# A change to a kernel

A Trainium2 kernel in raw Bass. Each change is traced through the code before it is run; then its result is given, and at the end why.

## The inputs

From the reference program:

~~~python
kernel_name = 'mk_xattn_seq_d1_seqx_r8_61e8bb'
~~~

The reference program's inputs, by name, type and shape:

~~~text
x: float32 [8, 256, 256]
ctx_2048: float32 [8, 1601, 256]
mask_BxS2_bf1: bool [8, 1601]
L0_xattn_ln1_w: float32 [256]
L0_xattn_ln1_b: float32 [256]
L0_xattn_q_w: float32 [256, 256]
L0_xattn_q_b: float32 [256]
L0_xattn_k_w: float32 [256, 256]
L0_xattn_k_b: float32 [256]
L0_xattn_v_w: float32 [256, 256]
L0_xattn_v_b: float32 [256]
L0_xattn_cproj_w: float32 [256, 256]
L0_xattn_cproj_b: float32 [256]
L0_xattn_ln2_w: float32 [256]
L0_xattn_ln2_b: float32 [256]
L0_xattn_fc_w: float32 [256, 1024]
L0_xattn_fc_b: float32 [1024]
L0_xattn_proj_w: float32 [1024, 256]
L0_xattn_proj_b: float32 [256]
~~~

## The kernel

This version passes the check below. Parts that the changes do not touch are left out, as marked.

~~~python
from contextlib import ExitStack
import numpy as np
import concourse.bass as bass
from concourse import mybir
F32 = mybir.dt.float32
F32R = mybir.dt.float32r
BF16 = mybir.dt.bfloat16
U8 = mybir.dt.uint8
I32 = mybir.dt.int32
ALU = mybir.AluOpType
ACT = mybir.ActivationFunctionType
AX = mybir.AxisListType
P = 128
B, LQ, LK, D = 8, 256, 1601, 256
H, HD = 16, 16
INNER = 4 * D
KC = D // P
TOK = B * LQ // P
QT = LQ // P
KT = -(-LK // P)
KP = KT * P
TAIL = LK - (KT - 1) * P
HG = 4
SLOTS = H // HG
HM = P // HD
VW = HD + 1
NT = [3, 3, 3, 4]
CH = len(NT)
T0 = [sum(NT[:c]) for c in range(CH)]
NK = [min(LK, (T0[c] + NT[c]) * P) - T0[c] * P for c in range(CH)]
NKE = [n + n % 2 for n in NK]
NKM = max(NKE)
QSTACK = ((0, 3), (3, 2), (5, 1))
ROWS = 6 * HD
MASKROW, MAXROW = ROWS, ROWS + 1
KROWS = ROWS + 4
SCALE = 1.0 / float(np.sqrt(HD))
EPS = 1e-5
MASKED = 1e30
LARGE = 1e30
TG = 512
NTG = B * LQ // TG
TT = TG // P
NI = INNER // P
QG = HG * LQ
PBUF = 4
LAG = 2
MAXSTEPS = [1, 3, 5, 7]
OPENSTEPS = [5, 6, 7, 9]
class Section:
    pass
BLOCKKEYS = [[(q * 256, q, 0, 256) for q in range(QT)]]
ALLKEYS = [[(0, q, k, min(401, LK - k))] for q in range(QT) for k in range(0, LK, 401)]
def build(nc, x, ctx_t, mask, w_kv, w_qc, fc, pj, cols, rows, ident, out):
    stack = ExitStack()
    with stack:
        def sb(name, shape, dt, where=stack):
            return where.enter_context(nc.sbuf_tensor(name, shape, dt))
        def sem(name):
            return stack.enter_context(nc.semaphore(name))
        k_scr = nc.dram_tensor("k_scr", [B, 2, 3, P, KP], BF16).ap()
        v_scr = nc.dram_tensor("v_scr", [B, SLOTS, P, KT * HG * VW], F32).ap()
        q_scr = nc.dram_tensor("q_scr", [B, 2, 3, P, LQ], BF16).ap()
        mask_scr = nc.dram_tensor("mask_scr", [B, LK], BF16).ap()
        some_scr = nc.dram_tensor("some_scr", [1, B], F32).ap()
        S = stack.enter_context(nc.psum_tensor("S", [P, 4, 512], F32))
        O = stack.enter_context(nc.psum_tensor("O", [P, 2, 512], F32))
        MB = stack.enter_context(nc.psum_tensor("MB", [P, 512], F32))
        XB = stack.enter_context(nc.psum_tensor("XB", [P, 512], F32))
        idn = sb("idn", [P, P], F32)
        xs = sb("xs", [P, TOK, D], F32)
# ... lines 72 to 75 left out
        hid = sb("hid", [P, TOK, D], F32)
# ... lines 77 to 80 left out
        rows_s = sb("rows_s", [P, 3, D], F32)
        w_qc_s = sb("w_qc_s", [P, 2, KC, D], F32)
        some = sb("some", [P, B], F32)
        ln1_w, ln1_b, ln2_w, ln2_b = (cols_s[:, 2 * i:2 * i + 2] for i in range(4))
        bq_s, bk_s, fcb_s = cols_s[:, 8:10], cols_s[:, 10:12], cols_s[:, 12:20]
        bv_s, bc_s, pjb_s = (rows_s[:, i, :] for i in range(3))
        mid = ExitStack()
# ... lines 88 to 90 left out
        early = ExitStack()
        w_raw = sb("w_raw", [P, 2, KC, D], F32, early)
        w_hi = sb("w_hi", [P, 2, KC, D], F32R, early)
        w_lo = sb("w_lo", [P, 2, KC, D], F32R, early)
        cT = sb("cT", [P, CH, KC, NKM], F32, early)
        c_hi = sb("c_hi", [P, 2, KC, NKM], F32R, early)
        c_lo = sb("c_lo", [P, 2, KC, NKM], F32R, early)
        kpart = sb("kpart", [P, 2, 2, 3, NKM], BF16, early)
        kres = sb("kres", [P, 2, NKM], F32, early)
        vst = sb("vst", [P, 2, SLOTS, max(NT), HG * VW], F32, early)
        ones = sb("ones", [3, KP], BF16, early)
        mk_u = sb("mk_u", [B, LK], U8, early)
        mk_f = sb("mk_f", [B, LK], F32, early)
        mk_b = sb("mk_b", [B, LK], BF16, early)
        some_b = sb("some_b", [B, 2], F32, early)
        xst = sb("xst", [P, QT, 6], F32, early)
# ... lines 107 to 112 left out
        xn = hid[:, 0:QT, :]
        xT = hid[:, QT:2 * QT, :]
        late = ExitStack()
        fc_raw = sb("fc_raw", [P, KC, INNER], F32, late)
        pj_raw = sb("pj_raw", [P, NI, D], F32, late)
        fc_hi = sb("fc_hi", [P, KC, INNER], F32R, late)
        fc_lo = sb("fc_lo", [P, KC, INNER], F32R, late)
        pj_hi = sb("pj_hi", [P, NI, D], F32R, late)
        pj_lo = sb("pj_lo", [P, NI, D], F32R, late)
        pr = sb("pr", [P, PBUF, QG], F32, late)
        mxp = sb("mxp", [P, QT, HG, 4], F32, late)
        mx = sb("mx", [P, 2, QT, HG], F32, late)
        mres = sb("mres", [HG, LQ], F32, late)
        mrow = sb("mrow", [HG, 2, 3, LQ], BF16, late)
        osb = sb("osb", [P, 2, LQ], F32, late)
        rec = sb("rec", [P, QT, HG], F32, late)
        att = sb("att", [P, QT, D], F32, late)
        attT = sb("attT", [P, KC, LQ], F32, late)
        late.close()
        yn = fc_raw[:].rearrange("p k (a d) -> p (k a) d", d=D).rearrange("p (a t) d -> p a t d", a=2)
        yT = pj_raw[:].rearrange("p (a k u) d -> p a k (u d)", a=2, k=KC)
# ... lines 134 to 139 left out
        g_lo = sb("g_lo", [P, NI, TG], F32R, last)
        ob = sb("ob", [P, 2, D], F32, last)
        last.close()
        cols_in, rows_in, wkv_in, wqc_in, idn_in, x_in, mask_in = map(
            sem, ("cols_in", "rows_in", "wkv_in", "wqc_in", "idn_in", "x_in", "mask_in"))
        ctx_in = [sem(f"ctx_in{c}") for c in range(CH)]
        k_out = [sem(f"k_out{i}") for i in range(2)]
        v_out = [sem(f"v_out{i}") for i in range(2)]
        q_out = sem("q_out")
        out_done = [sem(f"out_done{i}") for i in range(2)]
        mask_out, some_out, some_in, ones_in, mlpw_in = map(
            sem, ("mask_out", "some_out", "some_in", "ones_in", "mlpw_in"))
        pads_set, w_split, mask_steps = map(sem, ("pads_set", "w_split", "mask_steps"))
        hi_done, lo_done = sem("hi_done"), sem("lo_done")
        k_ready, kh_done, kres_done, km_done, kl_done = map(
            sem, ("k_ready", "kh_done", "kres_done", "km_done", "kl_done"))
        v_ready, v_done = sem("v_ready"), sem("v_done")
# ... lines 157 to 161 left out
        o_zeroed = sem("o_zeroed")
# ... lines 163 to 166 left out
            sem, ("fc_ready", "g_done", "ghi_done", "glo_done", "pj_ready", "ob_half", "ob_done"))
        KRES0 = 4
        V0 = 4
        VR0 = NT[-1] + 1
        KL0 = OUT0 = 1
        QF0 = 1
        EXP0 = 2
        O0 = 2
        ONE = 1
# ... lines 176 to 199 left out
        XU = SLOTS + 2
        LNVAR = 2 * QT + 1
        LNSTEPS = LNVAR + 5
        HEAD = TOK - QT
        first = section("first", BLOCKKEYS)
        whole = section("whole", ALLKEYS)
# ... lines 206 to 209 left out
        def v_bank(kt):
            return (O[:, 0, :], O[:, 1, :], MB[:, :], XB[:, :])[kt % 4]
        @block.sync
        def _(sp):
            def load_ctx(b, c):
                sp.dma_start(cT[:, c, :, 0:NK[c]], ctx_t[bass.ds(b, 1), :, :, T0[c] * P:T0[c] * P + NK[c]]
                             .rearrange("o k p t -> p (o k) t")).then_inc(ctx_in[c], 16)
            def store_kv(b, c):
                i, t, n = c % 2, T0[c] * P, NK[c]
                sp.wait_ge(kl_done, KL0 + 2 * (CH * b + c + 1))
                for mt in range(2):
                    sp.dma_start(k_scr[bass.ds(b, 1), mt, :, :, t:t + n].rearrange("o r p t -> p (o r) t"),
                                 kpart[:, i, mt, :, 0:n]).then_inc(k_out[i], 16)
                sp.wait_ge(v_done, V0 + KT * b + T0[c] + NT[c])
                sp.dma_start(v_scr[bass.ds(b, 1), :, :, T0[c] * HG * VW:(T0[c] + NT[c]) * HG * VW]
                             .rearrange("o s p w -> p (o s) w"),
                             vst[:, i, :, 0:NT[c], :].rearrange("p s t w -> p s (t w)")).then_inc(v_out[i], 16)
# ... lines 227 to 230 left out
            for s_ in (first, whole):
                for s in range(SLOTS):
                    sp.sem_inc(s_.mrow_in[s], ONE)
            sp.dma_start(w_raw[:], w_kv).then_inc(wkv_in, 16)
            for c in range(CH):
                load_ctx(0, c)
            sp.dma_start(w_qc_s[:], w_qc).then_inc(wqc_in, 16)
            sp.wait_ge(mask_steps, 4)
            sp.dma_start(mask_scr, mk_b[:]).then_inc(mask_out, 16)
# ... lines 240 to 244 left out
                         ones[:].unsqueeze(1).broadcast_to([3, H, KP])).then_inc(ones_in, 16)
            sp.dma_start(qst[MASKROW:MASKROW + 1, :, :, :].rearrange("p s h t -> p (s h) t"),
                         ones[0:1, 0:LQ].unsqueeze(1).broadcast_to([1, H, LQ])).then_inc(ones_in, 16)
            def store_q(b):
                for mt in range(2):
                    sp.wait_ge(ql_done, 2 * b + mt + 1)
                    sp.dma_start(q_scr[bass.ds(b, 1), mt].rearrange("o r p q -> p (o r) q"),
                                 qpart[:, mt, :, :]).then_inc(q_out, 16)
            with sp.Fori(0, B - 1) as b:
                for c in range(CH):
                    sp.wait_ge(lo_done, CH * b + c + 1)
                    load_ctx(b + 1, c)
                    store_kv(b, c)
                store_q(b)
            def fill_kv(s_, b, s):
                rows_of = k_scr[bass.ds(b, 1), s // 2].rearrange("o r (d h) t -> (o r d) h t", h=HM)[
                    :, HG * (s % 2):HG * (s % 2) + HG, 0:LK]
                for r0, parts in ((0, 3), (3 * HD, 2), (5 * HD, 1)):
                    sp.dma_start(kst[r0:r0 + parts * HD, s, :, 0:LK], rows_of[0:parts * HD]
                                 ).then_inc(s_.slot_in[s], 16)
                sp.dma_start(kst[MASKROW:MASKROW + 1, s, :, 0:LK],
                             mask_scr[bass.ds(b, 1), :].unsqueeze(1).broadcast_to([1, HG, LK])
                             ).then_inc(s_.slot_in[s], 16)
                sp.dma_start(vsl[:, s, :, :].rearrange("p t w -> p (t w)"),
                             v_scr[bass.ds(b, 1), s].rearrange("o p w -> (o p) w")).then_inc(s_.slot_in[s], 16)
            def fill_q(s_, b, s):
                for part, (g0, ng) in enumerate(QSTACK):
                    sp.dma_start(qst[g0 * HD:(g0 + ng) * HD, s, :, :].rearrange("p h q -> p (h q)"),
                                 q_scr[bass.ds(b, 1), s // 2, part].rearrange("o (d h) q -> o d (h q)", h=HM)[
                                     :, :, QG * (s % 2):QG * (s % 2) + QG].broadcast_to([ng, HD, QG])
                                 ).then_inc(s_.slot_in[s], 16)
            for i in range(2):
                sp.wait_ge(k_out[i], OUT0 + 16 * 2 * (B - 1) * CH // 2)
                sp.wait_ge(v_out[i], OUT0 + 16 * (B - 1) * CH // 2)
            sp.wait_ge(q_out, OUT0 + 16 * 2 * (B - 1))
            sp.wait_ge(mask_out, 16)
            sp.wait_ge(ones_in, 32)
            for c in range(CH):
                store_kv(B - 1, c)
                if c < SLOTS - 1:
                    fill_kv(first, 0, c)
                    fill_q(first, 0, c)
            store_q(B - 1)
            for i in range(2):
                sp.wait_ge(k_out[i], OUT0 + 16 * 2 * B * CH // 2)
                sp.wait_ge(v_out[i], OUT0 + 16 * B * CH // 2)
            sp.wait_ge(q_out, OUT0 + 16 * 2 * B)
            def send_rows(s_, b, s):
                sp.wait_ge(s_.mrow_done, SLOTS * b + s + 1)
                for part in range(3):
                    r = MAXROW + part
                    sp.dma_start(qst[r:r + 1, s, :, :], mrow[:, s % 2, part, :]).then_inc(s_.mrow_in[s], 16)
            def attention(s_, b, start, final):
                for s in range(SLOTS):
                    if s == 0 or not final:
                        sp.wait_ge(s_.o_ready, ONE + SLOTS * b + s)
                        fill_kv(s_, b if s == 0 else b + 1, (s + 3) % SLOTS)
                        fill_q(s_, b if s == 0 else b + 1, (s + 3) % SLOTS)
                    if start and s == 0:
                        send_rows(s_, b, 1)
                    if s < 2 or not final:
                        send_rows(s_, b if s < 2 else b + 1, (s + 2) % SLOTS)
            send_rows(first, 0, 0)
            attention(first, 0, True, False)
            sp.dma_start(fc_raw[:], fc).then_inc(mlpw_in, 16)
            sp.dma_start(pj_raw[:], pj).then_inc(mlpw_in, 16)
            with sp.Fori(1, B - 1) as b:
# ... lines 312 to 324 left out
            for i in range(2):
                sp.wait_ge(out_done[i], 16 * TOK // 2)
        @block.gpsimd
        def _(pool):
            nc.gpsimd.memset(ones[:], 1.0).then_inc(pads_set, 1)
            nc.gpsimd.memset(cT[:, CH - 1, :, NK[-1]:NKM], 0.0).then_inc(pads_set, 1)
            nc.gpsimd.memset(vst[:], 1.0).then_inc(pads_set, 1)
            pool.wait_ge(pads_set, 3)
            nc.gpsimd.memset(vst[64:P, 1, :, NT[-1] - 1, :], 0.0).then_inc(pads_set, 1)
            pool.wait_ge(pads_set, 4)
            nc.gpsimd.memset(kst[:, :, :, LK:KP], 0.0).then_inc(pads_set, 1)
            pool.wait_ge(pads_set, 5)
            nc.gpsimd.memset(vst[64:TAIL, 1, :, NT[-1] - 1, :], 1.0).then_inc(pads_set, 1)
            with pool.Fori(0, B) as b:
                for c in range(CH):
                    pool.wait_ge(hi_done, CH * b + c + 1)
                    i, n = c % 2, NKE[c]
                    nc.gpsimd.tensor_tensor(c_lo[:, i, :, 0:n], cT[:, c, :, 0:n], c_hi[:, i, :, 0:n].bitcast(F32),
                                            ALU.subtract).then_inc(lo_done, 1)
            pool.wait_ge(rows_in, 16)
            pool.wait_ge(xn_done, B)
            nc.gpsimd.tensor_tensor(xs[:], xs[:], bc_s.unsqueeze(1).broadcast_to([P, TOK, D]),
                                    ALU.add).then_inc(xb_done, 1)
            pool.wait_ge(mlpw_in, 32)
            nc.gpsimd.tensor_copy(fc_hi[:], fc_raw[:]).then_inc(mlpw_hi, 1)
            nc.gpsimd.tensor_copy(pj_hi[:], pj_raw[:]).then_inc(mlpw_hi, 1)
            pool.wait_ge(mlpw_hi, 2)
            nc.gpsimd.tensor_tensor(fc_lo[:], fc_raw[:], fc_hi[:].bitcast(F32), ALU.subtract).then_inc(mlpw_lo, 1)
            nc.gpsimd.tensor_tensor(pj_lo[:], pj_raw[:], pj_hi[:].bitcast(F32), ALU.subtract).then_inc(mlpw_lo, 1)
            for c in range(NTG):
                pool.wait_ge(yhi_done, c + 1)
                if c >= 2:
                    pool.wait_ge(fc_ready, NI * (c - 1))
                nc.gpsimd.tensor_tensor(y_lo[:, c % 2], yT[:, c % 2], y_hi[:, c % 2].bitcast(F32),
                                        ALU.subtract).then_inc(ylo_done, 1)
        @block.scalar
        def _(act):
            act.dma_start(mk_u[:], mask).then_inc(mask_in, 16)
            act.dma_start(cols_s[:], cols).then_inc(cols_in, 16)
            act.dma_start(rows_s[:], rows.partition_broadcast(P)).then_inc(rows_in, 16)
            act.dma_start(xs[:], x.rearrange("n p d -> p n d")).then_inc(x_in, 16)
            act.dma_start(idn[:], ident).then_inc(idn_in, 16)
            two_back = [T0[CH - 1] - KT, 0] + T0[1:CH - 1]
            def high(b, c):
                act.wait_ge(ctx_in[c], 16 * (b + 1))
                act.wait_ge(v_ready, VR0 + KT * b + two_back[c])
                nc.scalar.activation(c_hi[:, c % 2, :, 0:NKE[c]], cT[:, c, :, 0:NKE[c]], ACT.Copy
                                     ).then_inc(hi_done, 1)
            def k_parts(b, c):
                i, n = c % 2, NK[c]
                act.wait_ge(k_out[i], OUT0 + 16 * 2 * (2 * b + c // 2))
                for mt in range(2):
                    j = 2 * c + mt
                    act.wait_ge(k_ready, 2 * CH * b + j + 1)
                    nc.scalar.activation(kpart[:, i, mt, 0, 0:n], S[:, j % 4, 0:n], ACT.Identity,
                                         bias=bk_s[:, mt:mt + 1]).then_inc(kh_done, 1)
                if c == CH - 1:
                    x_t(b)
                for mt in range(2):
                    act.wait_ge(kres_done, KRES0 + 2 * (CH * b + c) + mt + 1)
                    nc.scalar.activation(kpart[:, i, mt, 1, 0:n], kres[:, mt, 0:n], ACT.Copy).then_inc(km_done, 1)
# ... lines 386 to 390 left out
            def q_parts(b):
                act.wait_ge(q_out, OUT0 + 16 * 2 * b)
                for mt in range(2):
                    act.wait_ge(qf_done, QF0 + 2 * b + mt + 1)
                    nc.scalar.activation(qpart[:, mt, 0, :], qf[:, mt, :], ACT.Copy).then_inc(qh_done, 1)
                for mt in range(2):
                    act.wait_ge(qres_done, 2 * b + mt + 1)
                    nc.scalar.activation(qpart[:, mt, 1, :], qres[:, mt, :], ACT.Copy).then_inc(qm_done, 1)
            def x_root(b):
                act.wait_ge(ln_steps, LNSTEPS * b + LNVAR)
                nc.scalar.activation(xrs[:, 1, :], xrs[:, 0, :], ACT.Sqrt).then_inc(root_done, 1)
            act.wait_ge(cols_in, 16)
            act.wait_ge(pads_set, 6)
            high(0, 0)
            with act.Fori(0, B - 1) as b:
                for c in range(CH):
                    high(b if c + 1 < CH else b + 1, (c + 1) % CH)
                    k_parts(b, c)
                    if c == 1:
                        x_root(b)
                q_parts(b)
            for c in range(CH):
                if c + 1 < CH:
                    high(B - 1, c + 1)
                k_parts(B - 1, c)
                if c == 1:
                    x_root(B - 1)
            q_parts(B - 1)
            assert PBUF >= LAG + 2 and (SLOTS * KT) % PBUF == 0 and (SLOTS * KT) % 2 == 0
            def attention(s_, b):
                for n in range(SLOTS * KT):
                    act.wait_ge(s_.scores_done, SLOTS * KT * b + n + 1)
                    nc.scalar.activation(pr[:, n % PBUF, :], S[:, 2 * (n % 2):2 * (n % 2) + 2, :]
                                         .rearrange("p a n -> p (a n)"), ACT.Exp).then_inc(s_.exp_done, 1)
# ... lines 425 to 457 left out
        def _(dve):
# ... lines 459 to 488 left out
            def k_low(b, c):
                i, n = c % 2, NK[c]
                for mt in range(2):
                    dve.wait_ge(km_done, 2 * (CH * b + c) + mt + 1)
                    nc.vector.tensor_tensor(kpart[:, i, mt, 2, 0:n], kres[:, mt, 0:n], kpart[:, i, mt, 1, 0:n],
                                            ALU.subtract).then_inc(kl_done, 1)
            def v_tiles(b, c):
                dve.wait_ge(v_out[c % 2], OUT0 + 16 * (2 * b + c // 2))
                for t in range(NT[c]):
                    kt = T0[c] + t
                    m = TAIL if kt == KT - 1 else P
                    dve.wait_ge(v_ready, VR0 + KT * b + kt + 1)
                    if c == CH - 1 and t == NT[c] - 1:
                        q_full(b)
                    nc.vector.tensor_tensor(
# ... lines 504 to 517 left out
                dve.wait_ge(steps, before + 5)
            def x_sums(b):
                dve.wait_ge(x_in, 16)
                for q in range(QT):
                    nc.vector.bn_stats(xst[:, q, :], xs[:, bass.ds(QT * b + q, 1), :]).then_inc(ln_steps, 1)
            def x_moments(b):
                for q in range(QT):
                    nc.vector.bn_aggr(xmv[:, q, :], xst[:, q, :]).then_inc(ln_steps, 1)
                dve.wait_ge(ln_steps, LNSTEPS * b + 2 * QT)
                nc.vector.tensor_scalar(xrs[:, 0, :], xmv[:, :, 1], EPS, None, ALU.add).then_inc(ln_steps, 1)
# ... lines 528 to 531 left out
                                                   xmv[:, q, 0:1], xrs[:, 2, q:q + 1], ALU.subtract, ALU.mult)
                last.then_inc(xn_done, 1)
            def q_full(b):
                dve.wait_ge(q_ready, b + 1)
                for mt in range(2):
                    nc.vector.tensor_scalar(qf[:, mt, :], S[:, 1, mt * LQ:(mt + 1) * LQ], bq_s[:, mt:mt + 1],
                                            some[:, bass.ds(b, 1)], ALU.add, ALU.mult).then_inc(qf_done, 1)
            def q_rest(b):
                for mt in range(2):
# ... lines 541 to 543 left out
                for mt in range(2):
                    dve.wait_ge(qm_done, 2 * b + mt + 1)
                    nc.vector.tensor_tensor(qpart[:, mt, 2, :], qres[:, mt, :], qpart[:, mt, 1, :], ALU.subtract
                                            ).then_inc(ql_done, 1)
            dve.wait_ge(cols_in, 16)
            dve.wait_ge(rows_in, 16)
            dve.wait_ge(some_in, 16)
            dve.wait_ge(pads_set, 6)
            with dve.Fori(0, B) as b:
                for c in range(CH):
                    k_rest(b, c)
                    if c == 1:
                        dve.wait_ge(ln_steps, LNSTEPS * b + QT)
                    k_low(b, c)
                    if c == 1:
                        x_moments(b)
                    v_tiles(b, c)
                    if c == 0:
                        x_sums(b)
                    if c == 1:
# ... lines 564 to 575 left out
                    n = TT * t + i
                    nc.vector.tensor_scalar(dst[:, t % 2, i, :], src[:, n, :], mv[:, n, 0:1], rs[:, 2, n:n + 1],
                                            ALU.subtract, ALU.mult).then_inc(done, 1)
            nc.vector.memset(O[:, :, 0:LQ], 0.0).then_inc(o_zeroed, 1)
            def maxima_of(s_, n, s, h):
                for i, products in enumerate(s_.maxima):
                    use = s_.uses * n + h * len(s_.maxima) + i
                    dve.wait_ge(s_.max_ready, use + 1)
                    if s_ is first:
                        nc.vector.tensor_reduce(mx[:, s % 2, :, h], MB[:, :].rearrange("p (q k) -> p q k", q=QT),
                                                AX.X, ALU.max, negate=True).then_inc(s_.max_taken, 1)
                    else:
                        _, q, k, w = products[0]
                        nc.vector.tensor_reduce(mxp[:, q, h, i % 4:i % 4 + 1], MB[:, 0:w], AX.X, ALU.max
                                                ).then_inc(s_.max_taken, 1)
                if s_ is whole and h == HG - 1:
                    dve.wait_ge(s_.max_taken, ONE + s_.uses * n + HG * len(s_.maxima))
                    nc.vector.tensor_reduce(mx[:, s % 2], mxp[:], AX.X, ALU.max, negate=True
                                            ).then_inc(s_.mx_done, 1)
            def max_rows(s_, n, b, s):
                dve.wait_ge(s_.max_ready, s_.uses * (n + 1))
                dve.wait_ge(s_.mrow_in[(s + 2) % SLOTS], ONE + 16 * 3 * (b if s < 2 else b + 1))
                hi, mi, lo = (mrow[:, s % 2, part, :] for part in range(3))
                nc.vector.tensor_copy(hi, MB[0:HG, 0:LQ]).then_inc(s_.m_steps, 1)
                dve.wait_ge(s_.m_steps, 2 * n + 1)
                nc.vector.tensor_tensor(mres[:], MB[0:HG, 0:LQ], hi, ALU.subtract).then_inc(s_.max_taken, 1)
                dve.wait_ge(s_.max_taken, ONE + s_.uses * (n + 1))
                nc.vector.tensor_copy(mi, mres[:]).then_inc(s_.m_steps, 1)
                dve.wait_ge(s_.m_steps, 2 * n + 2)
                nc.vector.tensor_tensor(lo, mres[:], mi, ALU.subtract).then_inc(s_.mrow_done, 1)
# ... lines 606 to 633 left out
            def attention(s_, b, start, final):
                for s in range(SLOTS):
                    n = SLOTS * b + s
                    b2 = b if s < 2 else b + 1
                    s2 = (s + 2) % SLOTS
                    before = not (start and s == 0)
                    ahead = s < 2 or not final
                    if start and s == 0:
                        prepare(s_, b, 1)
                    if ahead:
                        maxima_of(s_, n + 2, s2, 0)
                    if before:
                        take_o(s_, n - 1, (s - 1) % SLOTS)
                    if ahead:
                        maxima_of(s_, n + 2, s2, 1)
                    if before:
                        divide(s_, b if s else b - 1, n - 1, (s - 1) % SLOTS)
                    if ahead:
                        maxima_of(s_, n + 2, s2, 2)
                        maxima_of(s_, n + 2, s2, 3)
                    if before and s == 0:
                        take_att_t(s_, b - 1)
                    if ahead:
                        max_rows(s_, n + 2, b2, s2)
                    if before and s == 0:
                        hidden(s_, b - 1)
# ... lines 660 to 668 left out
            def prepare(s_, b, s):
                for h in range(HG):
                    maxima_of(s_, SLOTS * b + s, s, h)
                max_rows(s_, SLOTS * b + s, b, s)
            def hid_rs(t0, t1):
                return [rs[:, i, t0:t1] for i in range(4)]
            prepare(first, 0, 0)
            dve.wait_ge(xb_done, 1)
            attention(first, 0, True, False)
            with dve.Fori(1, B - 1) as b:
# ... lines 679 to 732 left out
        def _(pe):
            def product3(dst, w, m):
                terms = [(a, c) for (wh, wl), (mh, ml) in zip(w, m) for a, c in ((wh, mh), (wh, ml), (wl, mh))]
                for i, (a, c) in enumerate(terms):
                    last = nc.tensor.matmul(dst, a, c, start=i == 0, stop=i == len(terms) - 1)
                return last
            pe.sem_inc(v_ready, VR0)
            pe.sem_inc(first.o_ready, ONE)
            pe.sem_inc(whole.o_ready, ONE)
            pe.wait_ge(w_split, 2)
            pe.wait_ge(idn_in, 16)
            pe.wait_ge(wqc_in, 16)
            with pe.Fori(0, B) as b:
                for c in range(CH):
                    i, n = c % 2, NKE[c]
                    pe.wait_ge(lo_done, CH * b + c + 1)
                    for mt in range(2):
                        j = 2 * c + mt
                        pe.wait_ge(kres_done, 2 * CH * b + j + 1)
                        if j == 1:
                            pe.wait_ge(qf_done, QF0 + 2 * b)
                        cut = slice(mt * P, (mt + 1) * P)
                        product3(S[:, j % 4, 0:n], [(w_hi[:, 0, k, cut], w_lo[:, 0, k, cut]) for k in range(KC)],
                                 [(c_hi[:, i, k, 0:n], c_lo[:, i, k, 0:n]) for k in range(KC)]
                                 ).then_inc(k_ready, 1)
                    if c == CH - 1:
                        pe.wait_ge(xn_done, b + 1)
                        pe.wait_ge(kres_done, 2 * CH * b + 2 * CH + 1)
                        for k in range(KC):
                            for q in range(QT):
                                last = nc.tensor.transpose(S[:, 0, k * LQ + q * P:k * LQ + (q + 1) * P],
                                                           xn[:, q, k * P:(k + 1) * P], idn[:])
                        last.then_inc(xt_ready, 1)
                    for t in range(NT[c]):
                        kt = T0[c] + t
                        m = TAIL if kt == KT - 1 else P
                        if kt == KT - 1:
                            pe.wait_ge(xt_done, KC * (b + 1))
                            pe.wait_ge(kres_done, 2 * CH * b + 2 * CH + 2)
                            for mt in range(2):
                                for k in range(KC):
# ... lines 774 to 776 left out
                            last.then_inc(q_ready, 1)
                        pe.wait_ge(v_done, KT * b + (V0 if kt == 0 else kt if kt < 4 else kt + 1))
                        cut = slice(t * P, t * P + m)
                        product3(v_bank(kt)[0:m, 0:D], [(c_hi[:, i, k, cut], c_lo[:, i, k, cut]) for k in range(KC)],
                                 [(w_hi[:, 1, k, :], w_lo[:, 1, k, :]) for k in range(KC)]).then_inc(v_ready, 1)
            def turn(dst, src, t, normed, taken, ready):
                for i in range(TT):
                    pe.wait_ge(normed, TT * max(t - 1, 0) + i + 1)
                    for k in range(KC):
# ... lines 786 to 791 left out
            def maxima_of(s_, n, b, s, h):
                if h == 0:
                    pe.wait_ge(s_.slot_in[s], 16 * 8 * (b + 1))
                for i, products in enumerate(s_.maxima):
                    pe.wait_ge(s_.max_taken, ONE + s_.uses * n + h * len(s_.maxima) + i)
                    for col, q, k, w in products:
                        last = nc.tensor.matmul(MB[:, col:col + w], qst[0:MASKROW + 1, s, h, q * P:(q + 1) * P],
                                                kst[0:MASKROW + 1, s, h, k:k + w], start=True, stop=True)
                    last.then_inc(s_.max_ready, 1)
            def max_rows(s_, n, s):
                pe.wait_ge(s_.max_taken, ONE + s_.uses * (n + 1) - 1)
                if s_ is whole:
                    pe.wait_ge(s_.mx_done, n + 1)
                for q in range(QT):
                    last = nc.tensor.matmul(MB[0:HG, q * P:(q + 1) * P], mx[:, s % 2, q, :], idn[:],
                                            start=True, stop=True)
                last.then_inc(s_.max_ready, 1)
# ... lines 809 to 827 left out
            def turn_o(s_, b, n, s):
                pe.wait_ge(s_.o_taken, O0 + n + 1)
                pe.wait_ge(s_.x_taken, ONE + XU * b + s)
                for q in range(QT):
                    last = nc.tensor.transpose(XB[:, q * P:(q + 1) * P], osb[:, s % 2, q * P:(q + 1) * P], idn[:])
                last.then_inc(s_.x_ready, 1)
            def turn_att(s_, b):
                pe.wait_ge(s_.x_taken, ONE + XU * b + SLOTS)
                for k in range(KC):
                    for q in range(QT):
                        last = nc.tensor.transpose(XB[:, k * LQ + q * P:k * LQ + (q + 1) * P],
                                                   att[:, q, k * P:(k + 1) * P], idn[:])
                last.then_inc(s_.x_ready, 1)
            def project(s_, b):
                pe.wait_ge(s_.x_taken, ONE + XU * b + SLOTS + 1)
                for q in range(QT):
                    for k in range(KC):
                        last = nc.tensor.matmul(XB[:, q * D:(q + 1) * D], attT[:, k, q * P:(q + 1) * P],
                                                w_qc_s[:, 1, k, :], start=k == 0, stop=k == KC - 1)
                last.then_inc(s_.x_ready, 1)
            def attention(s_, b, start, final):
                for s in range(SLOTS):
                    n = SLOTS * b + s
                    b2 = b if s < 2 else b + 1
                    s2 = (s + 2) % SLOTS
                    before = not (start and s == 0)
                    ahead = s < 2 or not final
                    opening = start and s == 0
                    steps, rows_step = (OPENSTEPS, KT - 2) if opening else (MAXSTEPS, 9)
                    for kt in range(KT):
                        scores(s_, b, s, kt)
                        if opening and kt < HG:
                            maxima_of(s_, n + 1, b, 1, kt)
                        if opening and kt == HG:
                            max_rows(s_, n + 1, 1)
                        if ahead and kt in steps:
                            maxima_of(s_, n + 2, b2, s2, steps.index(kt))
                        if before and kt == 4:
                            turn_o(s_, b if s else b - 1, n - 1, (s - 1) % SLOTS)
                        if before and s == 0 and kt == 8:
                            turn_att(s_, b - 1)
                        if ahead and kt == rows_step:
                            max_rows(s_, n + 2, s2)
                        if before and s == 0 and kt == 11:
                            project(s_, b - 1)
                        if kt >= LAG:
                            values(s_, b, s, kt - LAG)
                        elif before:
                            values(s_, b if s else b - 1, (s - 1) % SLOTS, KT + kt - LAG)
# ... lines 877 to 880 left out
                turn_o(s_, b, SLOTS * (b + 1) - 1, SLOTS - 1)
                turn_att(s_, b)
                project(s_, b)
            pe.wait_ge(v_done, V0 + KT * B)
            def prepare(s_, b):
                for h in range(HG):
                    maxima_of(s_, SLOTS * b, b, 0, h)
                max_rows(s_, SLOTS * b, 0)
            prepare(first, 0)
            pe.wait_ge(kres_done, KRES0 + 2 * CH * B)
            pe.wait_ge(qf_done, QF0 + 2 * B)
            pe.wait_ge(o_zeroed, 1)
            attention(first, 0, True, False)
            with pe.Fori(1, B - 1) as b:
# ... lines 895 to 935 left out
def kernel(x, ctx_2048, mask_BxS2_bf1, **w):
# ... lines 937 to 960 left out
    aps = {n: nc.dram_tensor(f"in_{n}", a.shape, mybir.dt.from_np(a.dtype), kind="ExternalInput").ap()
           for n, a in arrays.items()}
    out = nc.dram_tensor("out", [B * LQ, D], F32, kind="ExternalOutput").ap()
# ... lines 964 to 967 left out
~~~

## The check

Each version is built for the chip and then run in the instruction-level simulator with its race detector on. The run must end, and the outputs must be finite and agree with the reference within bounds. A version can fail by a data race, a semaphore race, a deadlock, NaN or inf, wrong values, a read of memory that it has not written, or a refusal by the build. The simulator fills memory that was never written with NaN and refuses most reads of bytes that still belong to an earlier tile.

## Change 1, to the kernel above

~~~diff
--- before.py
+++ after.py
@@ -92,15 +92,15 @@
         w_raw = sb("w_raw", [P, 2, KC, D], F32, early)
         w_hi = sb("w_hi", [P, 2, KC, D], F32R, early)
         w_lo = sb("w_lo", [P, 2, KC, D], F32R, early)
-        cT = sb("cT", [P, CH, KC, NKM], F32, early)
-        c_hi = sb("c_hi", [P, 2, KC, NKM], F32R, early)
-        c_lo = sb("c_lo", [P, 2, KC, NKM], F32R, early)
+        cT = sb("cT", [P, 2, KC, NKM], F32, early)
+        c_hi = sb("c_hi", [P, CH, KC, NKM], F32R, early)
+        c_lo = sb("c_lo", [P, CH, KC, NKM], F32R, early)
         kpart = sb("kpart", [P, 2, 2, 3, NKM], BF16, early)
         kres = sb("kres", [P, 2, NKM], F32, early)
         vst = sb("vst", [P, 2, SLOTS, max(NT), HG * VW], F32, early)
         ones = sb("ones", [3, KP], BF16, early)
         mk_u = sb("mk_u", [B, LK], U8, early)
-        mk_f = sb("mk_f", [B, LK], F32, early)
+        mk_f = hid[0:B, 2 * QT:TOK, :].rearrange("p t d -> p (t d)")[:, 0:LK]
         mk_b = sb("mk_b", [B, LK], BF16, early)
         some_b = sb("some_b", [B, 2], F32, early)
         xst = sb("xst", [P, QT, 6], F32, early)
@@ -140,8 +140,8 @@
         g_lo = sb("g_lo", [P, NI, TG], F32R, last)
         ob = sb("ob", [P, 2, D], F32, last)
         last.close()
-        cols_in, rows_in, wkv_in, wqc_in, idn_in, x_in, mask_in = map(
-            sem, ("cols_in", "rows_in", "wkv_in", "wqc_in", "idn_in", "x_in", "mask_in"))
+        cols_in, rows_in, wkv_in, wqc_in, idn_in, x_in, xrest_in, mask_in = map(
+            sem, ("cols_in", "rows_in", "wkv_in", "wqc_in", "idn_in", "x_in", "xrest_in", "mask_in"))
         ctx_in = [sem(f"ctx_in{c}") for c in range(CH)]
         k_out = [sem(f"k_out{i}") for i in range(2)]
         v_out = [sem(f"v_out{i}") for i in range(2)]
@@ -167,7 +167,6 @@
             sem, ("fc_ready", "g_done", "ghi_done", "glo_done", "pj_ready", "ob_half", "ob_done"))
         KRES0 = 4
         V0 = 4
-        VR0 = NT[-1] + 1
         KL0 = OUT0 = 1
         QF0 = 1
         EXP0 = 2
@@ -212,7 +211,7 @@
         @block.sync
         def _(sp):
             def load_ctx(b, c):
-                sp.dma_start(cT[:, c, :, 0:NK[c]], ctx_t[bass.ds(b, 1), :, :, T0[c] * P:T0[c] * P + NK[c]]
+                sp.dma_start(cT[:, c % 2, :, 0:NK[c]], ctx_t[bass.ds(b, 1), :, :, T0[c] * P:T0[c] * P + NK[c]]
                              .rearrange("o k p t -> p (o k) t")).then_inc(ctx_in[c], 16)
             def store_kv(b, c):
                 i, t, n = c % 2, T0[c] * P, NK[c]
@@ -232,8 +231,9 @@
                 for s in range(SLOTS):
                     sp.sem_inc(s_.mrow_in[s], ONE)
             sp.dma_start(w_raw[:], w_kv).then_inc(wkv_in, 16)
-            for c in range(CH):
-                load_ctx(0, c)
+            load_ctx(0, 0)
+            load_ctx(0, 1)
+            sp.dma_start(xs[:, 0:QT, :], x[0:QT].rearrange("n p d -> p n d")).then_inc(x_in, 16)
             sp.dma_start(w_qc_s[:], w_qc).then_inc(wqc_in, 16)
             sp.wait_ge(mask_steps, 4)
             sp.dma_start(mask_scr, mk_b[:]).then_inc(mask_out, 16)
@@ -245,16 +245,24 @@
                          ones[:].unsqueeze(1).broadcast_to([3, H, KP])).then_inc(ones_in, 16)
             sp.dma_start(qst[MASKROW:MASKROW + 1, :, :, :].rearrange("p s h t -> p (s h) t"),
                          ones[0:1, 0:LQ].unsqueeze(1).broadcast_to([1, H, LQ])).then_inc(ones_in, 16)
+            sp.dma_start(xs[:, QT:TOK, :], x[QT:TOK].rearrange("n p d -> p n d")).then_inc(xrest_in, 16)
             def store_q(b):
                 for mt in range(2):
                     sp.wait_ge(ql_done, 2 * b + mt + 1)
                     sp.dma_start(q_scr[bass.ds(b, 1), mt].rearrange("o r p q -> p (o r) q"),
                                  qpart[:, mt, :, :]).then_inc(q_out, 16)
-            with sp.Fori(0, B - 1) as b:
+            def advance(b, c):
+                sp.wait_ge(lo_done, CH * b + c + 1)
+                load_ctx(b if c < 2 else b + 1, (c + 2) % CH)
+                store_kv(b, c)
+            def all_out(batches):
+                for i in range(2):
+                    sp.wait_ge(k_out[i], OUT0 + 16 * 2 * batches * CH // 2)
+                    sp.wait_ge(v_out[i], OUT0 + 16 * batches * CH // 2)
+                sp.wait_ge(q_out, OUT0 + 16 * 2 * batches)
+            with sp.Fori(0, B - 2) as b:
                 for c in range(CH):
-                    sp.wait_ge(lo_done, CH * b + c + 1)
-                    load_ctx(b + 1, c)
-                    store_kv(b, c)
+                    advance(b, c)
                 store_q(b)
             def fill_kv(s_, b, s):
                 rows_of = k_scr[bass.ds(b, 1), s // 2].rearrange("o r (d h) t -> (o r d) h t", h=HM)[
@@ -273,22 +281,23 @@
                                  q_scr[bass.ds(b, 1), s // 2, part].rearrange("o (d h) q -> o d (h q)", h=HM)[
                                      :, :, QG * (s % 2):QG * (s % 2) + QG].broadcast_to([ng, HD, QG])
                                  ).then_inc(s_.slot_in[s], 16)
-            for i in range(2):
-                sp.wait_ge(k_out[i], OUT0 + 16 * 2 * (B - 1) * CH // 2)
-                sp.wait_ge(v_out[i], OUT0 + 16 * (B - 1) * CH // 2)
-            sp.wait_ge(q_out, OUT0 + 16 * 2 * (B - 1))
+            all_out(B - 2)
             sp.wait_ge(mask_out, 16)
             sp.wait_ge(ones_in, 32)
             for c in range(CH):
-                store_kv(B - 1, c)
-                if c < SLOTS - 1:
-                    fill_kv(first, 0, c)
-                    fill_q(first, 0, c)
-            store_q(B - 1)
-            for i in range(2):
-                sp.wait_ge(k_out[i], OUT0 + 16 * 2 * B * CH // 2)
-                sp.wait_ge(v_out[i], OUT0 + 16 * B * CH // 2)
-            sp.wait_ge(q_out, OUT0 + 16 * 2 * B)
+                advance(B - 2, c)
+                if c == 0:
+                    fill_kv(first, 0, 0)
+                    fill_q(first, 0, 0)
+            store_q(B - 2)
+            for c in range(CH):
+                if c < 2:
+                    advance(B - 1, c)
+                else:
+                    store_kv(B - 1, c)
+                if c == 0:
+                    fill_kv(first, 0, 1)
+                    fill_q(first, 0, 1)
             def send_rows(s_, b, s):
                 sp.wait_ge(s_.mrow_done, SLOTS * b + s + 1)
                 for part in range(3):
@@ -305,6 +314,10 @@
                     if s < 2 or not final:
                         send_rows(s_, b if s < 2 else b + 1, (s + 2) % SLOTS)
             send_rows(first, 0, 0)
+            store_q(B - 1)
+            fill_kv(first, 0, 2)
+            fill_q(first, 0, 2)
+            all_out(B)
             attention(first, 0, True, False)
             sp.dma_start(fc_raw[:], fc).then_inc(mlpw_in, 16)
             sp.dma_start(pj_raw[:], pj).then_inc(mlpw_in, 16)
@@ -327,7 +340,7 @@
         @block.gpsimd
         def _(pool):
             nc.gpsimd.memset(ones[:], 1.0).then_inc(pads_set, 1)
-            nc.gpsimd.memset(cT[:, CH - 1, :, NK[-1]:NKM], 0.0).then_inc(pads_set, 1)
+            nc.gpsimd.memset(cT[:, 1, :, NK[-1]:NKM], 0.0).then_inc(pads_set, 1)
             nc.gpsimd.memset(vst[:], 1.0).then_inc(pads_set, 1)
             pool.wait_ge(pads_set, 3)
             nc.gpsimd.memset(vst[64:P, 1, :, NT[-1] - 1, :], 0.0).then_inc(pads_set, 1)
@@ -338,8 +351,8 @@
             with pool.Fori(0, B) as b:
                 for c in range(CH):
                     pool.wait_ge(hi_done, CH * b + c + 1)
-                    i, n = c % 2, NKE[c]
-                    nc.gpsimd.tensor_tensor(c_lo[:, i, :, 0:n], cT[:, c, :, 0:n], c_hi[:, i, :, 0:n].bitcast(F32),
+                    n = NKE[c]
+                    nc.gpsimd.tensor_tensor(c_lo[:, c, :, 0:n], cT[:, c % 2, :, 0:n], c_hi[:, c, :, 0:n].bitcast(F32),
                                             ALU.subtract).then_inc(lo_done, 1)
             pool.wait_ge(rows_in, 16)
             pool.wait_ge(xn_done, B)
@@ -362,13 +375,12 @@
             act.dma_start(mk_u[:], mask).then_inc(mask_in, 16)
             act.dma_start(cols_s[:], cols).then_inc(cols_in, 16)
             act.dma_start(rows_s[:], rows.partition_broadcast(P)).then_inc(rows_in, 16)
-            act.dma_start(xs[:], x.rearrange("n p d -> p n d")).then_inc(x_in, 16)
             act.dma_start(idn[:], ident).then_inc(idn_in, 16)
-            two_back = [T0[CH - 1] - KT, 0] + T0[1:CH - 1]
             def high(b, c):
                 act.wait_ge(ctx_in[c], 16 * (b + 1))
-                act.wait_ge(v_ready, VR0 + KT * b + two_back[c])
-                nc.scalar.activation(c_hi[:, c % 2, :, 0:NKE[c]], cT[:, c, :, 0:NKE[c]], ACT.Copy
+                if not isinstance(b, int) or b > 0:
+                    act.wait_ge(v_ready, KT * (b - 1) + T0[c] + NT[c])
+                nc.scalar.activation(c_hi[:, c, :, 0:NKE[c]], cT[:, c % 2, :, 0:NKE[c]], ACT.Copy
                                      ).then_inc(hi_done, 1)
             def k_parts(b, c):
                 i, n = c % 2, NK[c]
@@ -401,20 +413,23 @@
                 nc.scalar.activation(xrs[:, 1, :], xrs[:, 0, :], ACT.Sqrt).then_inc(root_done, 1)
             act.wait_ge(cols_in, 16)
             act.wait_ge(pads_set, 6)
-            high(0, 0)
+            for c in range(2):
+                high(0, c)
+            for c in range(2):
+                high(0, c + 2)
+                k_parts(0, c)
             with act.Fori(0, B - 1) as b:
-                for c in range(CH):
-                    high(b if c + 1 < CH else b + 1, (c + 1) % CH)
-                    k_parts(b, c)
-                    if c == 1:
-                        x_root(b)
+                x_root(b)
+                for c in range(2):
+                    high(b + 1, c)
+                    k_parts(b, c + 2)
                 q_parts(b)
-            for c in range(CH):
-                if c + 1 < CH:
-                    high(B - 1, c + 1)
+                for c in range(2):
+                    high(b + 1, c + 2)
+                    k_parts(b + 1, c)
+            x_root(B - 1)
+            for c in range(2, CH):
                 k_parts(B - 1, c)
-                if c == 1:
-                    x_root(B - 1)
             q_parts(B - 1)
             assert PBUF >= LAG + 2 and (SLOTS * KT) % PBUF == 0 and (SLOTS * KT) % 2 == 0
             def attention(s_, b):
@@ -497,7 +512,7 @@
                 for t in range(NT[c]):
                     kt = T0[c] + t
                     m = TAIL if kt == KT - 1 else P
-                    dve.wait_ge(v_ready, VR0 + KT * b + kt + 1)
+                    dve.wait_ge(v_ready, KT * b + kt + 1)
                     if c == CH - 1 and t == NT[c] - 1:
                         q_full(b)
                     nc.vector.tensor_tensor(
@@ -518,6 +533,8 @@
                 dve.wait_ge(steps, before + 5)
             def x_sums(b):
                 dve.wait_ge(x_in, 16)
+                if not isinstance(b, int):
+                    dve.wait_ge(xrest_in, 16)
                 for q in range(QT):
                     nc.vector.bn_stats(xst[:, q, :], xs[:, bass.ds(QT * b + q, 1), :]).then_inc(ln_steps, 1)
             def x_moments(b):
@@ -532,6 +549,7 @@
                                                    xmv[:, q, 0:1], xrs[:, 2, q:q + 1], ALU.subtract, ALU.mult)
                 last.then_inc(xn_done, 1)
             def q_full(b):
+                dve.wait_ge(some_in, 16)
                 dve.wait_ge(q_ready, b + 1)
                 for mt in range(2):
                     nc.vector.tensor_scalar(qf[:, mt, :], S[:, 1, mt * LQ:(mt + 1) * LQ], bq_s[:, mt:mt + 1],
@@ -547,16 +565,22 @@
                                             ).then_inc(ql_done, 1)
             dve.wait_ge(cols_in, 16)
             dve.wait_ge(rows_in, 16)
-            dve.wait_ge(some_in, 16)
             dve.wait_ge(pads_set, 6)
-            with dve.Fori(0, B) as b:
+            def batch(b, final):
                 for c in range(CH):
+                    opening = final and c == CH - 1
                     k_rest(b, c)
                     if c == 1:
                         dve.wait_ge(ln_steps, LNSTEPS * b + QT)
+                    if opening:
+                        maxima_of(first, 0, 0, 0)
                     k_low(b, c)
                     if c == 1:
                         x_moments(b)
+                    if opening:
+                        for h in range(1, HG):
+                            maxima_of(first, 0, 0, h)
+                        max_rows(first, 0, 0, 0)
                     v_tiles(b, c)
                     if c == 0:
                         x_sums(b)
@@ -576,7 +600,6 @@
                     n = TT * t + i
                     nc.vector.tensor_scalar(dst[:, t % 2, i, :], src[:, n, :], mv[:, n, 0:1], rs[:, 2, n:n + 1],
                                             ALU.subtract, ALU.mult).then_inc(done, 1)
-            nc.vector.memset(O[:, :, 0:LQ], 0.0).then_inc(o_zeroed, 1)
             def maxima_of(s_, n, s, h):
                 for i, products in enumerate(s_.maxima):
                     use = s_.uses * n + h * len(s_.maxima) + i
@@ -672,7 +695,11 @@
                 max_rows(s_, SLOTS * b + s, b, s)
             def hid_rs(t0, t1):
                 return [rs[:, i, t0:t1] for i in range(4)]
-            prepare(first, 0, 0)
+            batch(0, False)
+            with dve.Fori(1, B - 1) as b:
+                batch(b, False)
+            batch(B - 1, True)
+            nc.vector.memset(O[:, :, 0:LQ], 0.0).then_inc(o_zeroed, 1)
             dve.wait_ge(xb_done, 1)
             attention(first, 0, True, False)
             with dve.Fori(1, B - 1) as b:
@@ -736,15 +763,10 @@
                 for i, (a, c) in enumerate(terms):
                     last = nc.tensor.matmul(dst, a, c, start=i == 0, stop=i == len(terms) - 1)
                 return last
-            pe.sem_inc(v_ready, VR0)
-            pe.sem_inc(first.o_ready, ONE)
-            pe.sem_inc(whole.o_ready, ONE)
-            pe.wait_ge(w_split, 2)
-            pe.wait_ge(idn_in, 16)
-            pe.wait_ge(wqc_in, 16)
-            with pe.Fori(0, B) as b:
+            def batch(b, final):
                 for c in range(CH):
-                    i, n = c % 2, NKE[c]
+                    opening = final and c == CH - 1
+                    n = NKE[c]
                     pe.wait_ge(lo_done, CH * b + c + 1)
                     for mt in range(2):
                         j = 2 * c + mt
@@ -753,9 +775,14 @@
                             pe.wait_ge(qf_done, QF0 + 2 * b)
                         cut = slice(mt * P, (mt + 1) * P)
                         product3(S[:, j % 4, 0:n], [(w_hi[:, 0, k, cut], w_lo[:, 0, k, cut]) for k in range(KC)],
-                                 [(c_hi[:, i, k, 0:n], c_lo[:, i, k, 0:n]) for k in range(KC)]
+                                 [(c_hi[:, c, k, 0:n], c_lo[:, c, k, 0:n]) for k in range(KC)]
                                  ).then_inc(k_ready, 1)
+                        if opening:
+                            if mt == 0:
+                                pe.wait_ge(v_done, KT * b + V0 + 7)
+                            maxima_of(first, 0, 0, 0, mt)
                     if c == CH - 1:
+                        pe.wait_ge(idn_in, 16)
                         pe.wait_ge(xn_done, b + 1)
                         pe.wait_ge(kres_done, 2 * CH * b + 2 * CH + 1)
                         for k in range(KC):
@@ -763,10 +790,13 @@
                                 last = nc.tensor.transpose(S[:, 0, k * LQ + q * P:k * LQ + (q + 1) * P],
                                                            xn[:, q, k * P:(k + 1) * P], idn[:])
                         last.then_inc(xt_ready, 1)
+                    if opening:
+                        maxima_of(first, 0, 0, 0, 2)
                     for t in range(NT[c]):
                         kt = T0[c] + t
                         m = TAIL if kt == KT - 1 else P
                         if kt == KT - 1:
+                            pe.wait_ge(wqc_in, 16)
                             pe.wait_ge(xt_done, KC * (b + 1))
                             pe.wait_ge(kres_done, 2 * CH * b + 2 * CH + 2)
                             for mt in range(2):
@@ -777,8 +807,12 @@
                             last.then_inc(q_ready, 1)
                         pe.wait_ge(v_done, KT * b + (V0 if kt == 0 else kt if kt < 4 else kt + 1))
                         cut = slice(t * P, t * P + m)
-                        product3(v_bank(kt)[0:m, 0:D], [(c_hi[:, i, k, cut], c_lo[:, i, k, cut]) for k in range(KC)],
+                        product3(v_bank(kt)[0:m, 0:D], [(c_hi[:, c, k, cut], c_lo[:, c, k, cut]) for k in range(KC)],
                                  [(w_hi[:, 1, k, :], w_lo[:, 1, k, :]) for k in range(KC)]).then_inc(v_ready, 1)
+                        if opening and t == 0:
+                            maxima_of(first, 0, 0, 0, 3)
+                            max_rows(first, 0, 0)
+                            pe.wait_ge(first.max_taken, ONE + first.uses)
             def turn(dst, src, t, normed, taken, ready):
                 for i in range(TT):
                     pe.wait_ge(normed, TT * max(t - 1, 0) + i + 1)
@@ -881,12 +915,17 @@
                 turn_o(s_, b, SLOTS * (b + 1) - 1, SLOTS - 1)
                 turn_att(s_, b)
                 project(s_, b)
-            pe.wait_ge(v_done, V0 + KT * B)
             def prepare(s_, b):
                 for h in range(HG):
                     maxima_of(s_, SLOTS * b, b, 0, h)
                 max_rows(s_, SLOTS * b, 0)
-            prepare(first, 0)
+            pe.sem_inc(first.o_ready, ONE)
+            pe.sem_inc(whole.o_ready, ONE)
+            pe.wait_ge(w_split, 2)
+            with pe.Fori(0, B - 1) as b:
+                batch(b, False)
+            batch(B - 1, True)
+            pe.wait_ge(v_done, V0 + KT * B)
             pe.wait_ge(kres_done, KRES0 + 2 * CH * B)
             pe.wait_ge(qf_done, QF0 + 2 * B)
             pe.wait_ge(o_zeroed, 1)
~~~

### Trace

1. The hunks, in order.
 - Allocations: `cT` has 2 chunk slots instead of 4; `c_hi` and `c_lo` have 4 instead of 2. `mk_f` becomes a view of `hid`.
 - Semaphores: `xrest_in` is added and `VR0` goes.
 - Sync: `load_ctx` uses slot `c % 2`; `xs` is loaded in two DMAs; `advance` and `all_out` replace the old loop body and waits; the fills of slots 0, 1 and 2 move.
 - Pool: the pad memset goes to `cT[:, 1]`; `c_lo` is indexed by `c`.
 - Scalar: the `xs` load goes; `high` waits for the previous batch's V tiles; the loop is rotated by two chunks.
 - Vector: `x_sums` and `q_full` waits move; `batch(b, final)` runs `maxima_of` and `max_rows` for slot 0 inside the last batch's chunk 3; the `O` memset moves behind the batches.
 - Tensor: `batch(b, final)` with the same opening work in bank MB; the `idn_in` and `wqc_in` waits move inside.

2. Sizes. NK = 384, 384, 384, 449, so NKM = 450. `cT` falls from 14400 to 7200 bytes per partition; `c_hi` and `c_lo` rise from 7200 to 14400 each, a growth of 7200. `mk_f` gives back 6404. Net growth is about 800 bytes. The persistent and early tensors come to about 204 KB of the roughly 208 KiB (212992 bytes) usable on trn2, with several of them unseen, so a refusal for space is unlikely but not summable.

3. Does `mk_f` collide with `xn` and `xT`? It takes `hid[0:8, 4:16]`, 12 * 256 = 3072 elements, of which 1601 are used. `xn` is tiles 0 to 1 and `xT` tiles 2 to 3. The `hid` tiles from 4 on are hidden-state storage needed only from attention on. Closed.

4. Can a `cT` slot be overwritten early? `advance` waits `lo_done >= CH*b+c+1` before loading chunk c+2 into slot `c % 2`. `lo_done` comes from Pool's subtract, which waited `hi_done`, so both readers have finished. The pad column 449 of slot 1 is never overwritten: chunk 1 loads 0:384 and chunk 3 loads 0:449. Closed.

5. Can `c_hi[c]` be overwritten early? `act.wait_ge(v_ready, KT * (b - 1) + T0[c] + NT[c])` demands that the last V product of that chunk in batch b-1 is complete. TensorE matmuls complete in program order, so the K products before it are complete too. `c_lo` follows through `hi_done`. Closed.

6. `xs`: `x_sums(0)` needs tiles 0 to 1, under `x_in`. The loop batches also wait `xrest_in`. `x_sums(7)` has an integer b and no such wait, but it follows the loop on the same engine. Pool's `xs` add waits `xn_done` B. Closed.

7. Bank MB in the opening. PE waits `v_done >= KT*b + 4 + 7`, so V tiles 0 to 6 have been taken, and tile 6 is the last in MB before tile 10. Tile 8 uses O0 and tile 9 uses O1. Tile 10 comes after `pe.wait_ge(first.max_taken, ONE + first.uses)`, uses being 5 by the four maxima and one rows step. No bank clash.

8. Does the opening deadlock? PE issues K product mt 0, maxima 0, K product mt 1, then maxima 1, which needs Vector's maxima 0. Vector reaches maxima 0 after `k_rest`, and both K products are issued before maxima 1. `k_low` needs `km_done`, behind `x_t`, behind PE's transposes, and those follow maxima 1. Maxima 2 and 3 follow. Maxima 3 waits for tile 9, whose wait is `KT*b+10`, tile 5 taken. `max_rows` waits `mrow_in` at only ONE. No cycle.

9. The opening writes `mx`, `mres` and `mrow`, which are declared in `late`, while the last batch still uses `early`. Do they share bytes? `early` and `late` cannot both fit beside the persistent tensors (about 117 + 87 + 76 KB), so `late` lies over `early`. The line closing `early` is among the left-out lines 107 to 112. Offsets from the common base, alignment padding aside:
 - late: six weight tensors of 8192 reach 49152; `pr` to 65536; `mxp` to 65664; `mx` to 65728; `mres` to 66752; `mrow` to 69824.
 - early, before: weights 12288, `cT` 26688, `c_hi` 33888, `c_lo` 41088, `kpart` 51888, `kres` 55488, `vst` 64192, `ones` 67520. There `mx` lay in `ones`, and `mres` and `mrow` in `ones`, `mk_u` and `mk_f`, all finished by then.
 - early, after: `cT` 19488, `c_hi` 33888, `c_lo` 48288, `kpart` 59088, `kres` 62688, `vst` 62688 to 71392.
 So `mx`, `mres` and `mrow` now lie inside `vst`.

10. Who uses `vst` at that time? `vst[:, 0]` is 62688 to 67040. `mx` begins 2976 bytes into it: slot s = 2 (2176 to 3264), byte 800, which is the end of t = 2 (544 to 816). Chunk 2 of batch 7 stores t = 0 to 2 of every s from `vst[:, 0]`, so its DMA reads those bytes. `mres`, 3040 to 4064, also covers s = 3, t = 0 to 2, on partitions 0 to 3. A padding of 16 or 32 bytes moves none of this clear.

11. Is that DMA ordered before the writes? `store_kv(B - 1, 2)` waits `v_done` for tiles through 8, then issues the DMA with `then_inc(v_out[0], 16)`. Vector goes from chunk 2's `v_tiles` to `k_rest(7, 3)` and `maxima_of(first, 0, 0, 0)`, which writes `mx[:, 0, :, 0]` after `max_ready`. PE's path to it waits `slot_in[0]`, `lo_done`, `kres_done`, `v_done` and `max_taken`; ACT's `k_parts` waits `k_out`. None of the printed waits is on `v_out[0]` for chunk 2; `v_tiles(7, 3)` waits `v_out[1]`, later and for the other half. The `all_out(B)` wait stands on Sync only, after `send_rows`. `k_rest` is left out, but it deals with K residuals and the printed code gives it no use for `v_out`. The DMA read of `vst` and Vector's write of `mx` are unordered.

12. `mrow[:, 0]` spans 66752 to 68288, and `vst[:, 1]` begins at 67040. Vector writes `mrow` in `max_rows`, then `v_tiles(7, 3)` writes `vst[:, 1]` over its middle and low parts on partitions 0 to 3. `send_rows(first, 0, 0)` is issued after `store_kv(B - 1, 3)`, which waited for all those V tiles, so the rows sent are damaged as well. That is a value fault on top of the ordering fault.

13. Weighing: slot reuse, banks and counts close. The opening work moved into the last batch uses `late` storage that, with the enlarged `c_hi` and `c_lo`, lies over a live `vst`. The missing order between the V store's read and the write of `mx` is met first, with the race detector on; damaged maxima rows come after. The remaining doubt is the unseen allocation lines. Forecast: a data race.

Verdict before the run: it fails with a data race (chance of passing: 9 in 100).

### Result

The version failed with a data race.

~~~text
RaceCondition: Single-core race (core 0)
WRITE(mx) without proper synchronization with prior op READ(vst) that updates v_out0 to 257, but this WRITE only waited on v_out0 >= 241. The prior op is SDMA packets on HWDGE queue of SP (qSPDynamicHW) engines 0,1,2,3,4,5,6,7,8,9,10,11,12,13,14,15 (#163 on engine 0).
Prior Instruction I-309 :  SP DMACopy wait:S[v_done]>=104 out=[dt.float32@v_scr_set+3168664:[[884, 128], [113152, 4], [1, 204]]] in=[dt.float32@vst_set:[[2176, 128], [272, 4], [1, 204]]] queue=qSPDynamicHW mode=Copy oob_is_err=True cce_op=AluOpType.bypass single_packet=False ant_dge_precooked=True  update:S[v_out0]+=16
Current Instruction I-2070 : DVE TensorReduce wait:S[first_max_ready]>=1 out=[dt.float32@mx_set:[[16, 128], [4, 2]]] in=[dt.float32@MB_set:[[512, 128], [256, 2], [1, 256]]] op=AluOpType.max axis=AxisListType.X negate=True  update:S[first_max_taken]++1
~~~

## Trying a fix

Steps 9 to 11 found it: DVE I-2070 writes `mx` over `vst[:, 0]`, still read by SP I-309 for chunk 2 of batch 7; `v_out0` is known at 241, not 257. Reordering `early` separates the bytes, keeps the overlap, and also mends `mrow` (step 12) and `pr` over `kpart`.

~~~diff
--- before.py
+++ after.py
@@ -90,17 +90,17 @@
         vsl = sb("vsl", [P, SLOTS, KT, HG * VW], F32, mid)
         early = ExitStack()
-        w_raw = sb("w_raw", [P, 2, KC, D], F32, early)
-        w_hi = sb("w_hi", [P, 2, KC, D], F32R, early)
-        w_lo = sb("w_lo", [P, 2, KC, D], F32R, early)
+        kpart = sb("kpart", [P, 2, 2, 3, NKM], BF16, early)
+        vst = sb("vst", [P, 2, SLOTS, max(NT), HG * VW], F32, early)
         cT = sb("cT", [P, 2, KC, NKM], F32, early)
         c_hi = sb("c_hi", [P, CH, KC, NKM], F32R, early)
         c_lo = sb("c_lo", [P, CH, KC, NKM], F32R, early)
-        kpart = sb("kpart", [P, 2, 2, 3, NKM], BF16, early)
         kres = sb("kres", [P, 2, NKM], F32, early)
-        vst = sb("vst", [P, 2, SLOTS, max(NT), HG * VW], F32, early)
         ones = sb("ones", [3, KP], BF16, early)
         mk_u = sb("mk_u", [B, LK], U8, early)
         mk_f = hid[0:B, 2 * QT:TOK, :].rearrange("p t d -> p (t d)")[:, 0:LK]
         mk_b = sb("mk_b", [B, LK], BF16, early)
+        w_raw = sb("w_raw", [P, 2, KC, D], F32, early)
+        w_hi = sb("w_hi", [P, 2, KC, D], F32R, early)
+        w_lo = sb("w_lo", [P, 2, KC, D], F32R, early)
         some_b = sb("some_b", [B, 2], F32, early)
         xst = sb("xst", [P, QT, 6], F32, early)
~~~

`kpart` and `vst` end at 19504, below `pr` at 49152. `mx`, `mres` and `mrow`, 65664 to 69824, fall on `mk_b` (about 64064 to 67266) and `w_raw` (to about 71362), finished before `slot_in[0]` and `w_split` let PE reach `max_ready`. The space total stays, padding aside. The risk is in left-out allocations and in another race that the first one hid, since the opening overlaps more work. Chance of passing: 77 in 100.

The patched version passed the check.

The pass confirms that the new layout removes the reported overlap; the patched version was not run on a chip. It cures the fault by separating bytes, adds no wait and gives up neither the early opening work nor the shared storage. No run tested `mrow` or `pr` over `kpart` alone, so those two repairs stand on the printed offsets. The early end of `w_raw`'s use rests on the left-out splitting lines.

## Why change 1 failed

The deciding rule: an engine may write bytes that a DMA reads only when the write is ordered, directly or through other waits, after that DMA's completion. The Trainium skill's DMA page makes the completion semaphore the ordering available.

Before the change, `mx` lay in `ones`, and `prepare(first, 0, 0)` ran once, after the last batch.

A chip is exposed too (not run): the store may pick up `mx` bytes.

The trace in hindsight. Steps 9 to 11 decided it: the layout, then the missing wait on `v_out[0]` for chunk 2.

Step 12 is incomplete in "over its middle and low parts": alignment padding aside, `vst[:, 1]` starts at 67040, and the high part ends at 66752 + 512 = 67264, so its last 224 bytes lie in `vst[:, 1]` as well. That second fault was not met in a run; the patched version lacks it, as `mrow` no longer shares bytes with `vst`.

Step 10's "also covers s = 3, t = 0 to 2" is 16 bytes too wide: `mres` ends at 4064, t = 2 at 4080.

Step 9 rested on left-out lines for where `early` closes, and step 11 on the unseen `k_rest`; the failing run settles both. The patched version supports steps 2, 7 and 8 on space, banks and deadlock.

To carry over. When work is moved earlier into a phase whose scratch memory is overlaid, or buffers in that overlay are resized, recompute the byte ranges of each tensor that the moved work writes. Check every DMA that may still read or write those bytes for a completion wait on the writer's path.
